# A change to a kernel

A Trainium2 kernel in raw Bass. Each change is traced through the code before it is run; then its result is given, and at the end why.

## The inputs

From the reference program:

~~~python
kernel_name = 'mk_pixart_seq_d4_seqx_r8_6cc8f3'
~~~

The reference program's inputs, by name, type and shape:

~~~text
x: float32 [32, 100, 128]
cond_1024: float32 [32, 128]
ctx_1024: float32 [32, 1444, 128]
L0_xcond_W_mod: float32 [128, 768]
L0_xcond_b_mod: float32 [768]
L0_xcond_W_qkv: float32 [128, 384]
L0_xcond_b_qkv: float32 [384]
L0_xcond_W_proj: float32 [128, 128]
L0_xcond_b_proj: float32 [128]
L0_xcond_W_qc: float32 [128, 128]
L0_xcond_b_qc: float32 [128]
L0_xcond_W_kvc: float32 [128, 256]
L0_xcond_b_kvc: float32 [256]
L0_xcond_W_cproj: float32 [128, 128]
L0_xcond_b_cproj: float32 [128]
L0_xcond_W_mlp1: float32 [128, 512]
L0_xcond_b_mlp1: float32 [512]
L0_xcond_W_mlp2: float32 [512, 128]
L0_xcond_b_mlp2: float32 [128]
L1_xcond_ln1_g: float32 [128]
L1_xcond_ln1_b: float32 [128]
L1_xcond_aff1_w: float32 [128, 256]
L1_xcond_aff1_b: float32 [256]
L1_xcond_ln2_g: float32 [128]
L1_xcond_ln2_b: float32 [128]
L1_xcond_aff2_w: float32 [128, 256]
L1_xcond_aff2_b: float32 [256]
L1_xcond_sa_qw: float32 [128, 128]
L1_xcond_sa_qb: float32 [128]
L1_xcond_sa_kw: float32 [128, 128]
L1_xcond_sa_kb: float32 [128]
L1_xcond_sa_vw: float32 [128, 128]
L1_xcond_sa_vb: float32 [128]
L1_xcond_sa_ow: float32 [128, 128]
L1_xcond_sa_ob: float32 [128]
L1_xcond_ca_qw: float32 [128, 128]
L1_xcond_ca_qb: float32 [128]
L1_xcond_ca_kw: float32 [128, 128]
L1_xcond_ca_kb: float32 [128]
L1_xcond_ca_vw: float32 [128, 128]
L1_xcond_ca_vb: float32 [128]
L1_xcond_ca_ow: float32 [128, 128]
L1_xcond_ca_ob: float32 [128]
L1_xcond_ffn_w1: float32 [128, 512]
L1_xcond_ffn_b1: float32 [512]
L1_xcond_ffn_w2: float32 [512, 128]
L1_xcond_ffn_b2: float32 [128]
L2_xcond_ln_gamma: float32 [128]
L2_xcond_ln_beta: float32 [128]
L2_xcond_Wq: float32 [128, 128]
L2_xcond_Wk: float32 [128, 128]
L2_xcond_Wv: float32 [128, 128]
L2_xcond_router_W: float32 [384, 3]
L2_xcond_router_b: float32 [3]
L2_xcond_e_w1: float32 [3, 384, 256]
L2_xcond_e_b1: float32 [3, 256]
L2_xcond_e_w2: float32 [3, 256, 128]
L2_xcond_e_b2: float32 [3, 128]
L2_xcond_gate_w1: float32 [384, 128]
L2_xcond_gate_b1: float32 [128]
L2_xcond_gate_w2: float32 [128, 128]
L2_xcond_gate_b2: float32 [128]
L2_xcond_out_w: float32 [128, 128]
L2_xcond_out_b: float32 [128]
L3_xcond_adaln_w: float32 [128, 768]
L3_xcond_adaln_b: float32 [768]
L3_xcond_qkv_w: float32 [128, 384]
L3_xcond_qkv_b: float32 [384]
L3_xcond_sa_proj_w: float32 [128, 128]
L3_xcond_sa_proj_b: float32 [128]
L3_xcond_q_w: float32 [128, 128]
L3_xcond_q_b: float32 [128]
L3_xcond_kv_w: float32 [128, 256]
L3_xcond_kv_b: float32 [256]
L3_xcond_ca_proj_w: float32 [128, 128]
L3_xcond_ca_proj_b: float32 [128]
L3_xcond_fc1_w: float32 [128, 512]
L3_xcond_fc1_b: float32 [512]
L3_xcond_fc2_w: float32 [512, 128]
L3_xcond_fc2_b: float32 [128]
~~~

## The kernel

This version passes the check below. Parts that the changes do not touch are left out, as marked.

~~~python
import concourse.bass as bass
from concourse import mybir
from contextlib import ExitStack
F32 = mybir.dt.float32
BF16 = mybir.dt.bfloat16
ACT = mybir.ActivationFunctionType
ALU = mybir.AluOpType
AX = mybir.AxisListType
P = 128
B = 32
N = 100
S = 1444
T = B * N
HEADS = 16
HD = P // HEADS
CH = 4 * N
NCH = T // CH
BANK = 512
KTS = [min(128, S - k) for k in range(0, S, 128)]
PAIRS = HEADS // 2
# ... lines 21 to 23 left out
SROWS = 16 * SLOTS
MROWS = 6
ROWS = SROWS + MROWS
VW = HD + 1
# ... lines 28 to 49 left out
def tok(buf, c, n=CH):
    return buf[:, bass.ds(c * n, n)]
def bank(g, c):
    return g.ps[:, bass.ds(c * BANK, CH)]
# ... lines 54 to 57 left out
def batches_of(c):
    return [c * (CH // N) + j for j in range(CH // N)]
def pe_linear(g, pe, weights, sources, ready, per, free, full):
    for c in chunks(pe):
        if ready is not None:
            pe.wait_ge(ready, per * (c + 1))
        if free is not None:
            pe.wait_ge(free, c + 1)
        for k, (w, src) in enumerate(zip(weights, sources)):
            ins = g.nc.tensor.matmul(bank(g, c), w, src(c), start=(k == 0), stop=(k == len(weights) - 1))
        ins.then_inc(full, 1)
# ... lines 69 to 76 left out
def pe_variance(g, pe, sq, squared, var_full):
    for c in chunks(pe):
        pe.wait_ge(squared, c + 1)
        ins = g.nc.tensor.matmul(g.ps[0:NCH, 0:CH], g.colsel[:, c, :], tok(sq, c), start=(c == 0), stop=(c == NCH - 1))
# ... lines 81 to 108 left out
        g.nc.scalar.activation(tok(xn, b, N), tok(xn, b, N), ACT.Identity, bias=add[:, bass.ds(b, 1)]).then_inc(modulated, 1)
# ... lines 110 to 118 left out
        return bank(g, c) if c in self.banked else tok(self.f, c)
# ... lines 120 to 146 left out
    for c, before in zip(copied + [None], [None] + copied):
# ... lines 148 to 179 left out
def setup_phase(g, x, cond):
    nc = g.nc
    with ExitStack() as st:
        sem = Sems(g, st)
        xin = st.enter_context(nc.sbuf_tensor("xin", [N, B, P], F32))
        cin = st.enter_context(nc.sbuf_tensor("cin", [B, P], F32))
        loaded, cleared, diag, consts = sem("x_loaded"), sem("cleared"), sem("diagonal"), sem("constants")
        turned, copied, cturned, ctanh, ccopied = sem("x_turned"), sem("x_copied"), sem("cond_turned"), sem("cond_tanh"), sem("cond_copied")
        PER = 4
        with nc.Block() as block:
            @block.sync
            def _(sp):
                sp.dma_start(xin[:, :, :], x.rearrange("b n p -> n b p")).then_inc(loaded, 16)
                sp.dma_start(cin[:, :], cond).then_inc(loaded, 16)
            @block.gpsimd
            def _(pool):
                nc.gpsimd.memset(g.ident[:, :], 0.0).then_inc(cleared, 1)
                pool.wait_ge(cleared, 1)
                nc.gpsimd.affine_select(out=g.ident[:, :], in_=g.ident[:, :], compare_op=ALU.not_equal, fill=1.0,
                                        base=0, pattern=[[-1, P]], channel_multiplier=1).then_inc(diag, 1)
                nc.gpsimd.memset(g.meaner[:, :], 1.0 / P).then_inc(consts, 1)
                nc.gpsimd.memset(g.colsel[:, :, :], 0.0).then_inc(cleared, 1)
                pool.wait_ge(cleared, 2)
                for c in range(NCH):
                    nc.gpsimd.memset(g.colsel[:, c, c:c + 1], 1.0 / P).then_inc(consts, 1)
                nc.gpsimd.memset(g.zero[:, :], 0.0).then_inc(consts, 1)
                nc.gpsimd.memset(g.eps6[:, :], 1e-6).then_inc(consts, 1)
            @block.tensor
            def _(pe):
                pe.wait_ge(diag, 1)
                pe.wait_ge(loaded, 32)
                nc.tensor.transpose(g.ps[:, 7 * BANK:7 * BANK + B], cin[:, :], g.ident[0:B, 0:B]).then_inc(cturned, 1)
                pe.wait_ge(ccopied, 1)
                for b in range(B):
                    at = (b // PER) * BANK + (b % PER) * N
                    nc.tensor.transpose(g.ps[:, at:at + N], xin[:, b, :], g.ident[0:N, 0:N]).then_inc(turned, 1)
            @block.vector
            def _(dve):
                dve.wait_ge(diag, 1)
                for c in range(NCH):
                    nc.vector.tensor_copy(g.densel[:, c, :].rearrange("p (h d) -> p h d", d=HD),
                                          g.ident[:, :].rearrange("p (h d) -> p h d", d=HD)[:, :, c:c + 1].to_broadcast([P, HEADS, HD])).then_inc(consts, 1)
                dve.wait_ge(cturned, 1)
                nc.vector.tensor_copy(g.condT[:, :], g.ps[:, 7 * BANK:7 * BANK + B]).then_inc(ccopied, 1)
                dve.wait_ge(ctanh, 1)
                nc.vector.tensor_scalar(g.csilu[:, :], g.csilu[:, :], 0.5, 0.5, ALU.mult, ALU.add).then_inc(ccopied, 1)
                dve.wait_ge(ccopied, 2)
                nc.vector.tensor_tensor(g.csilu[:, :], g.csilu[:, :], g.condT[:, :], ALU.mult).then_inc(ccopied, 1)
                for c in chunks(dve):
                    dve.wait_ge(turned, PER * (c + 1))
                    nc.vector.tensor_copy(tok(g.xT, c), bank(g, c)).then_inc(copied, 1)
            @block.scalar
            def _(act):
                act.wait_ge(ccopied, 1)
                nc.scalar.activation(g.csilu[:, :], g.condT[:, :], ACT.Tanh, scale=0.5).then_inc(ctanh, 1)
def load_phase(g, loads, mods, clear_stacks=False):
    nc = g.nc
    with ExitStack() as st:
        sem = Sems(g, st)
        loaded, full, ready, stacks_set = sem("weights_loaded"), sem("mod_full"), sem("mod_ready"), sem("stacks_set")
# ... lines 240 to 248 stand in the diff
                for i, (out, w, src, bias, one) in enumerate(mods):
                    nc.tensor.matmul(g.ps[:, i * BANK:i * BANK + B], w, src, start=True, stop=True).then_inc(full, 1)
            @block.gpsimd
            def _(pool):
                if clear_stacks:
                    nc.gpsimd.memset(g.kst[1][:, :, 0:2 * CH], 0.0).then_inc(stacks_set, 1)
            @block.vector
            def _(dve):
                if clear_stacks:
                    nc.vector.memset(g.kst[0][SROWS:ROWS, :, 0:LAG * CH], 1.0).then_inc(stacks_set, 1)
                    nc.vector.memset(g.kst[2][:, :, 0:2 * CH], 0.0).then_inc(stacks_set, 1)
                dve.wait_ge(loaded, 16 * len(loads))
                for i, (out, w, src, bias, one) in enumerate(mods):
                    dve.wait_ge(full, i + 1)
                    nc.vector.tensor_scalar(out, g.ps[:, i * BANK:i * BANK + B], bias, 1.0 if one else 0.0,
                                            ALU.add, ALU.add).then_inc(ready, 1)
def permute_phase(g, sb, weights, biases):
# ... lines 266 to 268 left out
    src = lambda w: w.rearrange("p (e j d) -> p e d j", e=2, d=HD)
    with ExitStack() as st:
        sem = Sems(g, st)
        perm_ready, turned, copied = sem("perm_ready"), sem("bias_turned"), sem("permuted")
        with nc.Block() as block:
            @block.vector
            def _(dve):
                nc.vector.tensor_copy(out(perm), src(g.ident[:, :])).then_inc(perm_ready, 1)
                nc.vector.tensor_copy(out(wq), src(weights[0])).then_inc(copied, 1)
                nc.vector.tensor_copy(out(wk), src(weights[1])).then_inc(copied, 1)
                dve.wait_ge(turned, 1)
                nc.vector.tensor_copy(b2[:, :], g.ps[:, 0:2]).then_inc(copied, 1)
            @block.tensor
            def _(pe):
                pe.wait_ge(perm_ready, 1)
                nc.tensor.matmul(g.ps[:, 0:1], perm[:, :], biases[0], start=True, stop=True)
                nc.tensor.matmul(g.ps[:, 1:2], perm[:, :], biases[1], start=True, stop=True).then_inc(turned, 1)
# ... lines 286 to 289 left out
        sem = Sems(g, st)
# ... lines 291 to 293 left out
            def _(dve):
                n = 0
                for gamma, beta, ln_g, ln_b in pairs:
                    nc.vector.scalar_tensor_tensor(out=beta, in0=gamma, scalar=ln_b, in1=beta,
                                                   op0=ALU.mult, op1=ALU.add).then_inc(done, 1)
                    n += 1
                    dve.wait_ge(done, n)
                    nc.vector.tensor_scalar(gamma, gamma, ln_g, None, ALU.mult).then_inc(done, 1)
                    n += 1
def project_phase(g, src, xn, eps, mod, projections, residual=None, norm=True, attn=None):
    nc = g.nc
    with ExitStack() as st:
        sem = Sems(g, st)
        sq = st.enter_context(nc.sbuf_tensor(f"sq{g.serial}", [P, T], F32))
        npart = len(projections)
        parts = [st.enter_context(nc.sbuf_tensor(f"parts{g.serial}_{i}", [P, 3, T], BF16)) for i in range(npart)]
        A = attention_close_sems(sem) if attn else None
        centered, squared, std_ready, rstd_ready = sem("centered"), sem("squared"), sem("std_ready"), sem("rstd_ready")
        mean_full, var_full, var_read = sem("mean_full"), sem("var_full"), sem("var_read")
        spread, normed, scaled, modulated = sem("spread"), sem("normed"), sem("scaled"), sem("modulated")
# ... lines 314 to 323 left out
        with nc.Block() as block:
            @block.tensor
            def _(pe):
                if attn:
                    pe_attention_close(g, pe, attn, A)
                free = A.bank_read if attn else None
                if norm:
                    pe_linear(g, pe, [g.meaner[:, :]], [src_tok], x_ready, x_per, free, mean_full)
                    pe_variance(g, pe, sq, squared, var_full)
                    pe_spread_rstd(g, pe, rstd_ready, spread)
                    free = None
                for i, (w, bias, dram, scale) in enumerate(projections):
                    pe_linear(g, pe, [w], [lambda c: tok(xin, c)], xin_ready, xin_per, free, full[i])
                    free = splits[i].f_ready
# ... lines 338 to 351 left out
            def _(act):
                if attn:
                    act_attention_close(g, act, attn, A, sq)
                if norm:
                    act_square(g, act, xn, sq, centered, squared)
                    act_std(g, act, var_read, std_ready)
                    if mod:
                        act_shift(g, act, xn, mod[1], scaled, modulated)
                for i in range(npart):
                    act_split(g, act, splits[i])
            @block.gpsimd
            def _(pool):
                for i in range(npart):
                    pool_split(g, pool, splits[i])
            @block.sync
            def _(sp):
                for i, (w, bias, dram, scale) in enumerate(projections):
                    if dram is g.qx:
                        sp_queries_out(g, sp, parts[i], splits[i], stored[i])
                    else:
                        sp_parts_out(g, sp, parts[i], dram, splits[i], stored[i])
# ... lines 373 to 405 left out
        g.nc.scalar.activation(tok(g.oT, c), tok(g.oT, c), ACT.Identity, bias=attn["vb"]).then_inc(A.o_ready, 1)
# ... lines 407 to 410 left out
        g.nc.scalar.activation(tok(moved, c), bank(g, c), ACT.Identity, bias=attn["b"]).then_inc(A.bank_read, 1)
def mlp_phase(g, attn, eps, mod, w1, b1, w2, b2, gelu, gate):
    nc = g.nc
    with ExitStack() as st:
        sem = Sems(g, st)
        xn = st.enter_context(nc.sbuf_tensor(f"xn{g.serial}", [P, T], F32))
        sq = st.enter_context(nc.sbuf_tensor(f"sq{g.serial}", [P, T], F32))
# ... lines 418 to 420 left out
        A = attention_close_sems(sem)
# ... lines 422 to 427 left out
        with nc.Block() as block:
            @block.tensor
            def _(pe):
                pe_attention_close(g, pe, attn, A)
                pe_linear(g, pe, [g.meaner[:, :]], [lambda c: tok(g.xT, c)], *A.x(attn), A.bank_read, mean_full)
                pe_variance(g, pe, sq, squared, var_full)
                pe_spread_rstd(g, pe, rstd_ready, spread)
                free = None
                for m in range(4):
                    pe_linear(g, pe, [w1(m)], [lambda c: tok(xn, c)], modulated, 4, free, h_full[m])
                    free = h_ready[m]
                pe_linear(g, pe, [w2(m) for m in range(4)], [(lambda c, h=h: tok(h, c)) for h in hidden],
                          h_ready[3], 1, None, y_full)
# ... lines 441 to 475 left out
def self_attention_phase(g, wv, xn):
    nc, ps = g.nc, g.ps
    GB, G = CH // N, NCH
    H = 2 * GB
    MT = GB * HEADS // 4
# ... lines 481 to 483 left out
    ST_BANK, O_BANKS, M_BANK = 0, (4 * BANK, 7 * BANK), 5 * BANK
    V_BANK = M_BANK + BANK
    with ExitStack() as st:
        sem = Sems(g, st)
        sb = lambda name, shape, dt=F32: st.enter_context(nc.sbuf_tensor(f"{name}_{g.serial}", shape, dt))
# ... lines 489 to 493 left out
        probs = [sb(f"probs{s}", [P, 8 * N]) for s in range(2)]
# ... lines 495 to 530 left out
        def pe_turn_max(k):
            wait(g.pe, m_read, MT * (k.b + 1))
            for bb in range(GB):
                ins = nc.tensor.transpose(ps[0:HEADS, M_BANK + N * bb:M_BANK + N * bb + N], maxima[:, bb, :], g.ident[0:N, 0:N])
            ins.then_inc(m_full, 1)
# ... lines 536 to 549 left out
        def pe_values(k, n):
# ... lines 551 to 557 left out
            for i in range(8):
# ... lines 559 to 561 left out
                ins = nc.tensor.matmul(ps[q:q + VW, o:o + N], vals[s][:, bb, h, :], probs[hf][0:N, N * i:N * i + N],
# ... lines 563 to 583 left out
        def act_group(k3, k2=None):
            before = Batch(0, k3.b - 1, LAG) if k3.b else None
            for n in range(H):
# ... lines 587 to 589 left out
                src = ps[0:N, (2 * hf) * BANK:(2 * hf + 2) * BANK].rearrange("p (k n) -> p k n", k=2)[:, :, 0:CH]
# ... lines 591 to 642 left out
        def sp_stacks(k):
            b, s, r, sp = k.b, k.s, k.r, g.sp
            wait(sp, st_full, H * (b - LAG + 1))
            for slot, part in enumerate(Q_PARTS):
                for e in range(2):
                    src = g.qscr[:, part, bass.ds(b * CH, CH)].rearrange("(j q) n -> q j n", q=16)[8 * e:8 * e + 8]
                    at = 16 * slot + 8 * e
                    sp.dma_start(queries[s][at:at + 8, :, CH * e:CH * e + CH], src).then_inc(q_loaded[s], 16)
            for slot, part in enumerate(K_PARTS):
                src = g.kall[:, part, bass.ds(b * CH, CH)].rearrange("(j q) n -> q j n", q=16)
# ... lines 653 to 698 left out
            def _(act):
                g.act = act
                act.wait_ge(set_up, SET_UP)
                act_values(known(0))
                act_group(known(0), known(1))
                for i in range(loops):
                    for u in range(1, LAG + 1):
                        act_group(at(i, u), at(i, u + 1))
                act_group(known(G - 1))
                act_out(known(G - 1))
                act_back(known(G - 1))
# ... lines 710 to 724 left out
            def _(pool):
                g.pool = pool
                for b in range(LAG):
                    pool_tokens(known(b))
                for b in range(LAG, G):
                    pool_tokens(known(b))
# ... lines 731 to 746 left out
class Slot:
# ... lines 748 to 750 left out
    def k(self, ahead):
        u = self.u + ahead
        if not self.looped and not 0 <= u < B:
            return None
        return Batch(self.i, u, self.lag)
def ring_tables(kt_tiles, skips):
    place, at = {}, 0
    order = []
    for kt, tiles in enumerate(kt_tiles):
# ... lines 760 to 769 left out
        i = same.index(tile)
        older[tile] = [(t, 0) for t in reversed(same[:i])] + [(t, -1) for t in reversed(same)]
    return place, older
def cross_attention_phase(g, wk, kb, wv, context):
    nc, ps = g.nc, g.ps
    kts = KTS
    KT = len(kts)
    H2 = 2 * KT
    widths, starts = [482, 482, 480], [0, 482, 964]
    MT = HEADS * 3
# ... lines 780 to 801 stand in the diff
        sem = Sems(g, st)
        sb = lambda name, shape, dt=F32: st.enter_context(nc.sbuf_tensor(f"{name}_{g.serial}", shape, dt))
        vals = [sb(f"vals{s}", [P, KT, HEADS, VW]) for s in range(LAG)]
        probs = [[sb(f"probs{i}{hf}", [P, 8 * N]) for hf in range(2)] for i in range(2)]
        spare = sb("spare", [1, 2])
        osb = [sb(f"osb{s}", [P, CH]) for s in range(LAG)]
        maxima = sb("maxima", [N, MT])
        rowmax = sb("rowmax", [N, HEADS])
        nparts = sb("nparts", [HEADS, 3, N], BF16)
        if kept:
            turned = [sb(f"ctxT{s}", [P, S]) for s in range(LAG)]
        else:
            ctok = [sb(f"ctok{s}", [P, KT, P]) for s in range(LAG)]
            turned = [sb("ctxT", [P, S])] * LAG
        kf = sb("kf", [P, S])
        parts = sb("kparts", [P, 3, S], BF16)
        if normed:
            stats = sb("stats", [P, KT, 6])
            meanvar = sb("meanvar", [P, KT, 2])
            rstd = sb("rstd", [P, KT])
# ... lines 822 to 837 left out
        def max_tile(slot, x):
            return (slot.k(1), x + MAX_A) if x < MT - MAX_A else (slot.k(2), x - (MT - MAX_A))
        def prep_batch(slot, name):
            return slot.k(2) if name[0] == "V" else slot.k(3)
        def pe_ring_free(slot, tile):
            for t, back in older[tile]:
                if t == "turn":
# ... lines 845 to 858 left out
        def pe_prep(slot, name):
# ... lines 860 to 865 left out
            if name[0] == "T":
# ... lines 867 to 871 left out
                for q, kt in enumerate(range(4 * i, 4 * i + 4)):
                    n = kts[kt]
                    ins = nc.tensor.transpose(ps[:, at + 128 * q:at + 128 * q + n], ctok[s][0:n, kt, :], g.ident[0:n, 0:n])
            elif name[0] == "K":
# ... lines 876 to 881 left out
                ins = nc.tensor.matmul(ps[:, at:at + w], wk, turned[s][:, a:a + w], start=True, stop=True)
            else:
                if i == 0 and not kept:
                    wait(g.pe, p_read, S1 * b + PREP_INDEX["T2"] + 1)
                for q, kt in enumerate(range(4 * i, 4 * i + 4)):
                    n = kts[kt]
                    ins = nc.tensor.matmul(ps[0:n, at + 128 * q:at + 128 * q + 128], turned[s][:, 128 * kt:128 * kt + n], wv,
# ... lines 889 to 904 left out
        def pe_turn_max(slot):
            k = slot.k(1)
            if k is None:
                return
            wait(g.pe, rowmax_ready, k.b + 1)
            pe_ring_free(slot, "turn")
            at = bank_of("turn")
            nc.tensor.transpose(ps[0:HEADS, at:at + N], rowmax[:, :], g.ident[0:N, 0:N]).then_inc(t_full, 1)
        def pe_scores(k, n):
# ... lines 914 to 918 left out
            for jj in range(4):
                o = ST_BANK + (2 * hf + jj // 2) * BANK + 2 * N * (jj % 2)
                ins = nc.tensor.matmul(ps[0:kts[kt], o:o + 2 * N], g.kst[s][0:KROWS, 4 * hf + jj, 128 * kt:128 * kt + kts[kt]],
                                       g.qst[s][0:KROWS, 4 * hf + jj, :], start=True, stop=True)
            ins.then_inc(st_full, 1)
        def pe_values(k, kt):
            b, s, r = k.b, k.s, k.r
            if kt == 0:
                wait(g.pe, o_read, b)
                wait(g.pe, p_read, S1 * b + PREP_INDEX["V2"] + 1)
            wait(g.pe, exp_done, H2 * b + 2 * kt + 2)
            for hf in range(2):
                for e in range(2):
                    for jj in range(4):
                        h, q = 8 * e + 4 * hf + jj, 32 * jj
                        o = O_BANK + N * (2 * e + hf)
                        ins = nc.tensor.matmul(ps[q:q + VW, o:o + N], vals[s][:, kt, h, :],
                                               probs[kt % 2][hf][:, N * (2 * jj + e):N * (2 * jj + e) + N],
                                               start=(kt == 0 and hf == 0 and e == 0), stop=(kt == KT - 1),
                                               skip_group_check=True)
            ins.then_inc(pv_done, 1)
        def pe_slot(slot):
            k, before = slot.k(0), slot.k(-1)
            for kt in range(KT):
# ... lines 943 to 952 stand in the diff
                    pe_values(before, KT - 1)
                if kt and k is not None:
# ... lines 955 to 960 stand in the diff
                return
            b, s, r = k.b, k.s, k.r
            act = g.act
            wait(act, p_full, S1 * b + PREP_INDEX[name] + 1)
            at = bank_of(name)
            if name[0] == "T":
                a = BANK * i
                w = min(BANK, S - a)
                if i == 0 and not normed:
                    wait(act, ctx_kept, 16 * b)
                nc.scalar.activation(turned[s][:, a:a + w], ps[:, at:at + w], ACT.Copy).then_inc(p_read, 1)
            elif name[0] == "K":
                if i == 0:
                    wait(act, parts_ready, len(CUTS) * b)
                a = BANK * i
                w = min(BANK, S - a)
                nc.scalar.activation(kf[:, a:a + w], ps[:, at:at + w], ACT.Identity, bias=kb).then_inc(p_read, 1)
            else:
                k0 = 4 * i
                if i == 0:
                    wait(act, pv_done, KT * (b - LAG + 1))
                full = 4 if i < 2 else 3
                ins = nc.scalar.activation(vals[s][:, k0:k0 + full, :, 0:HD],
                                           ps[:, at:at + 128 * full].rearrange("p (k h d) -> p k h d", k=full, h=HEADS),
                                           ACT.Copy)
                if i == 2:
                    n = kts[-1]
                    ins = nc.scalar.activation(vals[s][0:n, KT - 1, :, 0:HD],
                                               ps[0:n, at + 384:at + 512].rearrange("p (h d) -> p h d", h=HEADS),
                                               ACT.Copy)
                ins.then_inc(p_read, 1)
        def act_ctx_std(k):
            wait(g.act, aggregated, KT * (k.b + 1))
            nc.scalar.activation(rstd[:, :], meanvar[:, :, 1], ACT.Sqrt, bias=g.eps6[:, 0:1]).then_inc(ctx_std, 1)
        def act_exp(k, n):
# ... lines 996 to 998 left out
            wait(act, st_full, H2 * b + n + 1)
            wait(act, pv_done, KT * b + kt - 1)
            src = ps[0:kts[kt], (2 * hf) * BANK:(2 * hf + 2) * BANK].rearrange("p (k n) -> p k n", k=2)[:, :, 0:CH]
            nc.scalar.activation(probs[kt % 2][hf][0:kts[kt], :].rearrange("p (k n) -> p k n", k=2), src, ACT.Exp).then_inc(exp_done, 1)
        def act_slot(slot):
            k, k4 = slot.k(0), slot.k(4)
            for kt in range(KT):
                if k is not None:
                    act_exp(k, 2 * kt)
# ... lines 1008 to 1014 stand in the diff
                wait(g.dve, ctx_loaded[k.s], 32 * (k.r + 1))
                wait(g.dve, aggregated, KT * k.b)
            n = kts[kt]
            nc.vector.bn_stats(stats[0:n, kt, :], ctok[k.s][0:n, kt, :]).then_inc(stats_done, 1)
        def dve_aggregate(k):
            wait(g.dve, ctx_ready, 4 * k.b)
            wait(g.dve, stats_done, KT * (k.b + 1))
            nc.vector.memset(spare[0:1, 0:1], 0.0)
            for kt, n in enumerate(kts):
# ... lines 1024 to 1027 left out
        def dve_max(slot, x):
# ... lines 1029 to 1032 left out
            wait(dve, m_full, MT * k.b + t + 1)
# ... lines 1034 to 1039 left out
        def dve_rowmax(k):
            dve = g.dve
            wait(dve, m_read, MT * (k.b + 1))
# ... lines 1043 to 1045 left out
        def dve_negmax(k):
            b, dve = k.b, g.dve
            at = bank_of("turn")
# ... lines 1049 to 1058 left out
            wait(dve, neg_steps, 4 * b + 3)
            nc.vector.tensor_tensor(nparts[:, 2, :], rest, nparts[:, 1, :], ALU.subtract).then_inc(neg_steps, 1)
        def dve_out(k):
            wait(g.dve, pv_done, KT * (k.b + 1))
            nc.vector.tensor_copy(osb[k.s][:, :], ps[:, O_BANK:O_BANK + CH]).then_inc(o_read, 1)
        def dve_slot(slot):
            before, k1, k4 = slot.k(-1), slot.k(1), slot.k(4)
            for x in range(MT):
                dve_max(slot, x)
                if x == 2 and before is not None:
# ... lines 1069 to 1082 stand in the diff
        def pool_norm(k):
            b, s, r = k.b, k.s, k.r
            pool = g.pool
            wait(pool, rstd_done, b + 1)
            last, n = KT - 1, kts[-1]
            for step, (column, op) in enumerate(((meanvar[:, :, 0:1], ALU.subtract), (rstd[:, :].unsqueeze(2), ALU.mult))):
                if step:
                    wait(pool, ctx_ready, 4 * b + 2)
                nc.gpsimd.tensor_tensor(ctok[s][:, 0:last, :], ctok[s][:, 0:last, :],
                                        column[:, 0:last, :].to_broadcast([P, last, P]), op).then_inc(ctx_ready, 1)
                nc.gpsimd.tensor_tensor(ctok[s][0:n, last, :], ctok[s][0:n, last, :],
                                        column[0:n, last, :].to_broadcast([n, P]), op).then_inc(ctx_ready, 1)
        def pool_split_keys(k):
# ... lines 1096 to 1099 left out
            for i, (a, z) in enumerate(CUTS):
                wait(pool, p_read, S1 * b + PREP_INDEX["K0"] + (i + 1 if len(CUTS) == 3 else 3))
                done = 3 * (len(CUTS) * b + i)
# ... lines 1103 to 1109 left out
        def pool_slot(slot):
            k3, k4 = slot.k(3), slot.k(4)
            if k3 is not None:
                pool_split_keys(k3)
            if normed and k4 is not None:
                pool_norm(k4)
        def sp_load_ctx(k):
# ... lines 1117 to 1123 left out
            full = KT - 1
            sp.dma_start(ctok[s][:, 0:full, :], g.ctx[bass.ds(b, 1), 0:128 * full, :].rearrange("a (k p) c -> p (a k) c", p=P)).then_inc(ctx_loaded[s], 16)
            sp.dma_start(ctok[s][0:kts[-1], full, :], g.ctx[bass.ds(b, 1), 128 * full:S, :].rearrange("a p c -> p (a c)")).then_inc(ctx_loaded[s], 16)
        def sp_stacks(k):
# ... lines 1128 to 1133 left out
            for e in range(2):
                for part, (first, copies) in enumerate(Q_SLOTS):
                    src = g.qx[b // per, e, part].rearrange("(d j) n -> d j n", j=PAIRS)[:, :, N * (b % per):N * (b % per) + N]
# ... lines 1137 to 1158 left out
        def sp_out(k):
# ... lines 1160 to 1164 left out
            src = g.oscr[s].rearrange("(c r) (a n) -> a c r n", r=32, n=N)
# ... lines 1166 to 1188 left out
            def _(pe):
                g.pe = pe
                pe.wait_ge(ones, set_up)
                for b in range(-3, 1):
                    pe_slot(known(b))
                for i in range(loops):
                    for u in range(1, LAG + 1):
                        pe_slot(looped(i, u))
                for b in range(LAG * loops + 1, B):
                    pe_slot(known(b))
                pe_values(known(B - 1).k(0), KT - 1)
# ... lines 1200 to 1277 left out
def l2_query_phase(g, nx, u, gamma, beta, eps, wq, wkT):
    nc = g.nc
    with ExitStack() as st:
        sem = Sems(g, st)
        sq = st.enter_context(nc.sbuf_tensor(f"sq{g.serial}", [P, T], F32))
# ... lines 1283 to 1288 left out
            def _(pe):
                pe_linear(g, pe, [g.meaner[:, :]], [lambda c: tok(g.xT, c)], None, 1, None, mean_full)
                pe_variance(g, pe, sq, squared, var_full)
                pe_spread_rstd(g, pe, rstd_ready, spread)
                pe_linear(g, pe, [wq], [lambda c: tok(nx, c)], affine, 1, None, q_full)
                pe_linear(g, pe, [wkT], [lambda c: tok(sq, c)], q_read, 1, q_read, u_full)
            @block.vector
            def _(dve):
                dve_center(g, dve, g.xT, nx, mean_full, centered)
                dve_rstd(g, dve, eps, var_full, var_read, std_ready, rstd_ready)
                for c in chunks(dve):
                    dve.wait_ge(spread, c + 1)
                    nc.vector.scalar_tensor_tensor(out=tok(nx, c), in0=tok(nx, c), scalar=gamma, in1=bank(g, c),
                                                   op0=ALU.mult, op1=ALU.mult).then_inc(scaled, 1)
# ... lines 1303 to 1315 left out
def l2_attention_phase(g, u):
    nc, ps = g.nc, g.ps
    kts = KTS
    full = len(kts) - 1
    P_BANK, E_BANK = 5 * BANK, 7 * BANK
    with ExitStack() as st:
        sem = Sems(g, st)
        sb = lambda name, shape, dt=F32: st.enter_context(nc.sbuf_tensor(f"{name}_{g.serial}", shape, dt))
# ... lines 1324 to 1341 left out
        def pe_scores(pe, k):
# ... lines 1343 to 1346 left out
            for t in range(3):
                a = BANK * t
                w = min(BANK, S - a)
                ins = nc.tensor.matmul(ps[0:N, a:a + w], ub[s][:, :], ctxT[s][:, a:a + w], start=True, stop=True)
            ins.then_inc(s_full, 1)
        def pe_turn_weights(pe, k, t):
# ... lines 1353 to 1356 left out
            for i, kt in enumerate(range(4 * t, 4 * t + 4)):
                o = P_BANK + BANK * (t % 2) + N * i
                n = kts[kt]
                ins = nc.tensor.transpose(ps[0:n, o:o + N], pq[s][:, 128 * kt:128 * kt + n], g.ident[0:N, 0:N])
            ins.then_inc(p_full, 1)
        def pe_evidence(pe, k):
# ... lines 1363 to 1366 left out
            for kt, n in enumerate(kts):
                ins = nc.tensor.matmul(ps[:, E_BANK:E_BANK + N], ctok[s][0:n, kt, :], pT[s][0:n, kt, :],
# ... lines 1369 to 1388 left out
        def dve_evidence(dve, k):
            b, s, r = k.b, k.s, k.r
            for t in range(3):
# ... lines 1392 to 1394 left out
                src = ps[:, P_BANK + BANK * (t % 2):P_BANK + BANK * (t % 2) + CH].rearrange("p (k n) -> p k n", n=N)
                if t < 2:
                    ins = nc.vector.tensor_copy(pT[s][:, 4 * t:4 * t + 4, :], src)
                else:
                    nc.vector.tensor_copy(pT[s][:, 4 * t:4 * t + 3, :], src[:, 0:3, :])
                    ins = nc.vector.tensor_copy(pT[s][0:kts[-1], full, :], src[0:kts[-1], 3, :])
# ... lines 1401 to 1412 left out
        with nc.Block() as block:
            @block.sync
            def _(sp):
                for b in range(LAG):
                    sp_load(sp, known(b))
                for i in range(loops):
                    for u in range(LAG):
                        sp_load(sp, at(i, u + LAG))
                for b in range(LAG * (loops + 1), B):
                    sp_load(sp, known(b))
            @block.gpsimd
            def _(pool):
                pool_query(pool, known(0))
                pool_query(pool, known(1))
                for i in range(loops + 1):
                    for u in range(LAG):
                        pool_query(pool, at(i, u + 2))
            @block.tensor
            def _(pe):
                for b in range(2):
                    pe_scores(pe, known(b))
                for b in range(B):
                    k, k2 = known(b), known(b + 2) if b + 2 < B else None
                    for t in range(2):
                        pe_turn_weights(pe, k, t)
                    if k2 is not None:
                        pe_scores(pe, k2)
                    pe_turn_weights(pe, k, 2)
                    pe_evidence(pe, k)
            @block.scalar
            def _(act):
                act_scores(act, known(0))
                act_scores(act, known(1))
                act_scores(act, known(2))
                for i in range(loops):
                    for u in range(1, LAG + 1):
                        act_scores(act, at(i, u + 2))
                for b in range(LAG * loops + 3, B):
                    act_scores(act, known(b))
            @block.vector
            def _(dve):
                def dve_batch(k, k1, k2):
# ... lines 1455 to 1457 left out
                    if k1 is not None:
                        dve_normalize_weights(dve, k1)
# ... lines 1460 to 1464 left out
                for i in range(loops):
                    for u in range(1, LAG + 1):
                        dve_batch(at(i, u), at(i, u + 1), at(i, u + 2))
                for b in range(LAG * loops + 1, B):
                    dve_batch(known(b), known(b + 1) if b + 1 < B else None, known(b + 2) if b + 2 < B else None)
def l2_experts_phase(g, nx, w):
    nc = g.nc
    E = 3
    with ExitStack() as st:
        sem = Sems(g, st)
# ... lines 1475 to 1483 stand in the diff
        exped, sum1, sum2, inv, weights = sem("router_exp"), sem("router_sum1"), sem("router_sum2"), sem("router_inv"), sem("router_weights")
        h_full = [[sem(f"hidden_full{e}{r}") for r in range(2)] for e in range(E)]
        h_read = [[sem(f"hidden_read{e}{r}") for r in range(2)] for e in range(E)]
        y_full, y_read, added = ([sem(f"expert_{n}{e}") for e in range(E)] for n in ("full", "read", "added"))
        g1_full, g1_read, g2_full, g2_read = sem("gate1_full"), sem("gate1_read"), sem("gate2_full"), sem("gate2_read")
        o_full, o_read, x_done = sem("delta_full"), sem("delta_read"), sem("x_done")
# ... lines 1490 to 1518 stand in the diff
                        nc.scalar.activation(tok(probs[e], c), tok(probs[e], c), ACT.Exp).then_inc(exped, 1)
                for e in range(E):
                    for r, h in enumerate((h0, h1)):
                        for c in chunks(act):
# ... lines 1523 to 1537 stand in the diff
                for c in chunks(dve):
                    dve.wait_ge(r_read[1], c + 1)
                    nc.vector.tensor_tensor(tok(top, c), tok(probs[0], c), tok(probs[1], c), ALU.max).then_inc(top1, 1)
                for c in chunks(dve):
                    dve.wait_ge(r_read[2], c + 1)
                    dve.wait_ge(top1, c + 1)
                    nc.vector.tensor_tensor(tok(top, c), tok(top, c), tok(probs[2], c), ALU.max).then_inc(top2, 1)
                for c in chunks(dve):
                    dve.wait_ge(top2, c + 1)
                    for e in range(E):
                        nc.vector.tensor_tensor(tok(probs[e], c), tok(probs[e], c), tok(top, c), ALU.subtract).then_inc(less, 1)
                for c in chunks(dve):
                    dve.wait_ge(exped, E * (c + 1))
                    nc.vector.tensor_tensor(tok(top, c), tok(probs[0], c), tok(probs[1], c), ALU.add).then_inc(sum1, 1)
                for c in chunks(dve):
                    dve.wait_ge(sum1, c + 1)
                    nc.vector.tensor_tensor(tok(top, c), tok(top, c), tok(probs[2], c), ALU.add).then_inc(sum2, 1)
# ... lines 1555 to 1557 left out
                for c in chunks(dve):
                    dve.wait_ge(inv, c + 1)
                    for e in range(E):
                        nc.vector.tensor_tensor(tok(probs[e], c), tok(probs[e], c), tok(top, c), ALU.mult).then_inc(weights, 1)
                for e in range(E):
                    for c in chunks(dve):
                        dve.wait_ge(y_full[e], c + 1)
                        dve.wait_ge(weights, E * (c + 1))
                        if e > 1:
                            dve.wait_ge(added[e - 1], c + 1)
                        nc.vector.scalar_tensor_tensor(out=tok(routed if e == 0 else term, c), in0=bank(g, c),
                                                       scalar=w["b2"][:, e:e + 1], in1=tok(probs[e], c),
                                                       op0=ALU.add, op1=ALU.mult).then_inc(y_read[e], 1)
                for c in chunks(dve):
                    dve.wait_ge(o_full, c + 1)
                    dve.wait_ge(added[E - 1], c + 1)
                    nc.vector.scalar_tensor_tensor(out=tok(term, c), in0=bank(g, c), scalar=w["ob"], in1=tok(h1, c),
                                                   op0=ALU.add, op1=ALU.mult).then_inc(o_read, 1)
                for c in chunks(dve):
                    dve.wait_ge(o_read, c + 1)
                    nc.vector.tensor_tensor(tok(g.xT, c), tok(g.xT, c), tok(term, c), ALU.add).then_inc(x_done, 1)
            @block.gpsimd
            def _(pool):
                for e in range(1, E):
                    for c in chunks(pool):
                        pool.wait_ge(y_read[e], c + 1)
                        nc.gpsimd.tensor_tensor(tok(routed, c), tok(routed, c), tok(term, c), ALU.add).then_inc(added[e], 1)
# ... lines 1585 to 1588 left out
        sem = Sems(g, st)
# ... lines 1590 to 1593 left out
            def _(pe):
                for b in range(B):
                    nc.tensor.transpose(g.ps[0:N, b * P:b * P + P], g.xT[:, b * N:b * N + N], g.ident[:, :]).then_inc(turned, 1)
            @block.vector
            def _(dve):
                for c in range(NCH):
                    dve.wait_ge(turned, PER * (c + 1))
                    nc.vector.tensor_copy(xout[:, PER * c:PER * c + PER, :],
                                          g.ps[0:N, c * BANK:c * BANK + BANK].rearrange("p (b f) -> p b f", f=P)).then_inc(copied, 1)
            @block.sync
            def _(sp):
                for c in range(NCH):
                    sp.wait_ge(copied, c + 1)
                    sp.dma_start(out[PER * c:PER * c + PER, :, :].rearrange("b n p -> n b p"),
                                 xout[:, PER * c:PER * c + PER, :]).then_inc(stored, 16)
                sp.wait_ge(stored, 16 * NCH)
def weight(w):
    return w.rearrange("(k p) m -> p k m", p=P)
def stack_scope(g, stack):
    nc = g.nc
    g.serial += 1
    g.kst = [stack.enter_context(nc.sbuf_tensor(f"kst{s}_{g.serial}", [P, PAIRS, S], BF16)) for s in range(LAG)]
    g.qst = [stack.enter_context(nc.sbuf_tensor(f"qst{s}_{g.serial}", [P, PAIRS, 2 * N], BF16)) for s in range(LAG)]
def transformer_layer(g, a, pre, names, eps, l1):
    nc = g.nc
    with ExitStack() as st:
        g.serial += 1
        sb = lambda name, shape: st.enter_context(nc.sbuf_tensor(f"{name}_{pre}", shape, F32))
        stack_scope(g, st)
        loads = []
# ... lines 1624 to 1628 left out
        if l1:
            get = lambda n: a[f"L1_xcond_{n}"]
# ... lines 1631 to 1636 left out
            w1, b1 = load("w1", get("ffn_w1"), [P, 4 * P]), load("b1", row(get("ffn_b1")), [P, 4])
# ... lines 1638 to 1645 left out
        else:
            get = lambda n: a[f"{pre}_xcond_{names[n]}"]
# ... lines 1648 to 1656 left out
            w1, b1 = load("w1", get("w1"), [P, 4 * P]), load("b1", row(get("b1")), [P, 4])
# ... lines 1658 to 1662 left out
        load_phase(g, loads, mods, clear_stacks=True)
# ... lines 1664 to 1668 left out
        with nc.sbuf_tensor(f"xn_{pre}", [P, T], F32) as xn:
# ... lines 1670 to 1672 left out
        with nc.sbuf_tensor(f"xn2_{pre}", [P, T], F32) as xn:
# ... lines 1674 to 1677 left out
def router_layer(g, a):
    nc = g.nc
    get = lambda n: a[f"L2_xcond_{n}"]
    with ExitStack() as st:
        sb = lambda name, shape: st.enter_context(nc.sbuf_tensor(f"{name}_L2", shape, F32))
        loads = []
# ... lines 1684 to 1690 left out
        router = load("router", weight(get("router_W")), [P, 3, 3])
        rb = load("rb", get("router_b").rearrange("(a e) -> a e", a=1).to_broadcast([P, 3]), [P, 3])
        w1 = load("ew1", get("e_w1").rearrange("e (k p) r -> p (e k) r", p=P), [P, 9, 2 * P])
        b1 = load("eb1", get("e_b1").rearrange("e (r p) -> p (e r)", p=P), [P, 6])
        w2 = load("ew2", get("e_w2").rearrange("e (k p) h -> p (e k) h", p=P), [P, 6, P])
        b2 = load("eb2", get("e_b2").rearrange("e p -> p e"), [P, 3])
        g1, gb1 = load("g1", weight(get("gate_w1")), [P, 3, P]), load("gb1", row(get("gate_b1")), [P, 1])
# ... lines 1698 to 1705 left out
                def _(pe):
                    nc.tensor.transpose(g.ps[:, 0:P], wk[:, :], g.ident[:, :]).then_inc(turned, 1)
                @block.vector
                def _(dve):
                    dve.wait_ge(turned, 1)
                    nc.vector.tensor_copy(wkT[:, :], g.ps[:, 0:P]).then_inc(copied, 1)
        nx = sb("nx", [P, T])
# ... lines 1713 to 1715 left out
        l2_experts_phase(g, nx, dict(wv=wv[:, :], ev=u, router=router, rb=rb, w1=w1[:].rearrange("p (e k) r -> p e k r", e=3),
                                     b1=b1, w2=w2[:].rearrange("p (e k) r -> p e k r", e=3), b2=b2, g1=g1, gb1=gb1[:, 0:1],
                                     g2=g2[:, :], gb2=gb2[:, 0:1], out=ow[:, :], ob=ob[:, 0:1]))
def program(nc, a, out, layers=(0, 1, 2, 3)):
    g = Ctx()
    g.nc, g.serial = nc, 0
    g.ctx = a["ctx_1024"]
    g.qscr = nc.dram_tensor("q_parts", (P, 3, T), BF16).ap()
    g.kall = nc.dram_tensor("k_parts", (P, 3, T), BF16).ap()
    g.qx = nc.dram_tensor("cross_q_parts", (NCH, 2, PARTS, HALF, CH), BF16).ap()
    g.ctxT = nc.dram_tensor("ctx_turned", (B, P, S), F32).ap()
# ... lines 1727 to 1729 left out
    g.oscr = [nc.dram_tensor(f"o_sums{s}", (P, CH), F32).ap() for s in range(LAG)]
    with ExitStack() as st:
        sb = lambda name, shape: st.enter_context(nc.sbuf_tensor(name, shape, F32))
        g.ps = st.enter_context(nc.psum_tensor("ps", [P, 8 * BANK], F32))
# ... lines 1734 to 1738 left out
        g.condT, g.csilu = sb("condT", [P, B]), sb("csilu", [P, B])
# ... lines 1740 to 1768 left out
~~~

## The check

Each version is built for the chip and then run in the instruction-level simulator with its race detector on. The run must end, and the outputs must be finite and agree with the reference within bounds. A version can fail by a data race, a semaphore race, a deadlock, NaN or inf, wrong values, a read of memory that it has not written, or a refusal by the build. The simulator fills memory that was never written with NaN and refuses most reads of bytes that still belong to an earlier tile.

## Change 1, to the kernel above

~~~diff
--- before.py
+++ after.py
@@ -240,9 +240,13 @@
         with nc.Block() as block:
             @block.sync
             def _(sp):
-                for dst, src in loads:
+                for dst, src in loads[0::2]:
                     sp.dma_start(dst, src, allow_slow_non_contiguous=True).then_inc(loaded, 16)
                 sp.wait_ge(loaded, 16 * len(loads))
+            @block.scalar
+            def _(act):
+                for dst, src in loads[1::2]:
+                    act.dma_start(dst, src, allow_slow_non_contiguous=True).then_inc(loaded, 16)
             @block.tensor
             def _(pe):
                 pe.wait_ge(loaded, 16 * len(loads))
@@ -780,22 +784,21 @@
     MAX_A = 16
     normed, kept = context == "normed", context == "kept"
     S1 = 6 if kept else 9
-    CUTS = [(0, BANK), (BANK, 2 * BANK), (2 * BANK, S)]
+    CUTS = [(0, S)] if normed else [(0, BANK), (BANK, 2 * BANK), (2 * BANK, S)]
     ST_BANK, O_BANK, RING = 0, 4 * BANK, 5 * BANK
-    TURN_KT = 9
-    STD_KT = 6
+    TURN_KT = 8
     QHALF, KROWS = HALF, P
     K_RUNS = ((0, 3), (3, 2), (5, 1))
     KW = 16 * 2 * len(K_RUNS)
     Q_SLOTS = ((0, 3), (3, 2), (5, 1))
     if kept:
-        PREPS = {0: ("V0",), 2: ("V1",), 3: ("V2",), 5: ("K0",), 6: ("K1",), 8: ("K2",)}
+        PREPS = {0: ("V0",), 1: ("V1",), 3: ("V2",), 4: ("K0",), 6: ("K1",), 7: ("K2",)}
         PREP_INDEX = {"K0": 0, "K1": 1, "K2": 2, "V0": 3, "V1": 4, "V2": 5}
     else:
-        PREPS = {0: ("V0",), 1: ("V1",), 2: ("V2",), 3: ("T0",), 4: ("T1",), 5: ("T2",), 6: ("K0",), 7: ("K1",), 8: ("K2",)}
+        PREPS = {1: ("V0", "V1"), 2: ("V2", "T0"), 3: ("T1", "T2"), 4: ("K0",), 5: ("K1", "K2")}
         PREP_INDEX = {"T0": 0, "T1": 1, "T2": 2, "K0": 3, "K1": 4, "K2": 5, "V0": 6, "V1": 7, "V2": 8}
-    ring_of = lambda kt: (list(PREPS.get(kt, ())) + (["turn"] if kt == TURN_KT else [])
-                          + [4 * kt, 4 * kt + 1, 4 * kt + 2, 4 * kt + 3])
+    ring_of = lambda kt: ([4 * kt, 4 * kt + 1, 4 * kt + 2, 4 * kt + 3] + (["turn"] if kt == TURN_KT else [])
+                          + list(PREPS.get(kt, ())))
     place, older = ring_tables([ring_of(kt) for kt in range(KT)], skips=("turn", 46))
     bank_of = lambda tile: RING + BANK * (place[tile] % 3)
     with ExitStack() as st:
@@ -943,10 +946,6 @@
                 if k is not None:
                     pe_scores(k, 2 * kt)
                     pe_scores(k, 2 * kt + 1)
-                for name in PREPS.get(kt, ()):
-                    pe_prep(slot, name)
-                if kt == TURN_KT:
-                    pe_turn_max(slot)
                 pe_max(slot, 4 * kt)
                 pe_max(slot, 4 * kt + 1)
                 if kt == 0 and before is not None:
@@ -955,6 +954,10 @@
                     pe_values(k, kt - 1)
                 pe_max(slot, 4 * kt + 2)
                 pe_max(slot, 4 * kt + 3)
+                if kt == TURN_KT:
+                    pe_turn_max(slot)
+                for name in PREPS.get(kt, ()):
+                    pe_prep(slot, name)
         def act_prep(slot, name):
             k, i = prep_batch(slot, name), int(name[1])
             if k is None:
@@ -1008,7 +1011,7 @@
                     act_exp(k, 2 * kt + 1)
                 for name in PREPS.get(kt, ()):
                     act_prep(slot, name)
-                if kt == STD_KT and normed and k4 is not None:
+                if kt == KT - 2 and normed and k4 is not None:
                     act_ctx_std(k4)
         def dve_stats(k, kt):
             if kt == 0:
@@ -1069,14 +1072,14 @@
                     dve_out(before)
                 if x == MT - MAX_A - 1 and k1 is not None:
                     dve_rowmax(k1)
-                if x == 4 * TURN_KT and k1 is not None:
+                if x == 4 * TURN_KT + 3 and k1 is not None:
                     dve_negmax(k1)
                 if normed and k4 is not None:
                     if 4 <= x < 4 + KT:
                         dve_stats(k4, x - 4)
-                    if x == 4 * STD_KT - 4:
+                    if x == MT - 8:
                         dve_aggregate(k4)
-                    if x == 4 * STD_KT + 4:
+                    if x == MT - 3:
                         dve_ctx_rstd(k4)
         def pool_copy(out, src):
             return nc.gpsimd.tensor_tensor(out, src, g.zero[0:src.shape[0], 0:1].to_broadcast(list(src.shape)), ALU.add)
@@ -1475,9 +1478,13 @@
         sb = lambda name: st.enter_context(nc.sbuf_tensor(f"{name}_{g.serial}", [P, T], F32))
         probs = [sb(f"router{e}") for e in range(E)]
         top, h0, h1, routed, term = sb("top"), sb("h0"), sb("h1"), sb("routed"), sb("term")
+        shift = st.enter_context(nc.sbuf_tensor(f"anchor_shift{g.serial}", [P, 3 * E + 1, B], F32))
         ev = w["ev"]
-        anchor = lambda c: g.condT[:, bass.ds(c * 4, 4)].unsqueeze(2).to_broadcast([P, 4, N])
-        combined = [lambda c: tok(nx, c), lambda c: tok(ev, c), anchor]
+        combined = [lambda c: tok(nx, c), lambda c: tok(ev, c)]
+        of_anchor = ([(w["router"][:, 2, e:e + 1].to_broadcast([P, P]), w["rb"][:, e:e + 1]) for e in range(E)]
+                     + [(w["w1"][:, e, 2, P * r:P * r + P], w["b1"][:, 2 * e + r:2 * e + r + 1]) for e in range(E) for r in range(2)]
+                     + [(w["g1"][:, 2, :], w["gb1"])])
+        anchor_full, anchor_read = sem("anchor_full"), sem("anchor_read")
         ev_full, ev_read = sem("evidence_full"), sem("evidence_read")
         r_full, r_read = [sem(f"logits_full{e}") for e in range(E)], [sem(f"logits_read{e}") for e in range(E)]
         top1, top2, less = sem("top1"), sem("top2"), sem("logits_less_top")
@@ -1490,29 +1497,38 @@
         with nc.Block() as block:
             @block.tensor
             def _(pe):
+                for i, (wa, bias) in enumerate(of_anchor):
+                    nc.tensor.matmul(g.ps[:, B * i:B * i + B], wa, g.condT[:, :], start=True, stop=True).then_inc(anchor_full, 1)
+                pe.wait_ge(anchor_read, len(of_anchor))
                 pe_linear(g, pe, [w["wv"]], [lambda c: tok(g.oT, c)], None, 1, None, ev_full)
                 free = ev_read
                 for e in range(E):
-                    pe_linear(g, pe, [w["router"][:, k, e:e + 1].to_broadcast([P, P]) for k in range(3)], combined,
+                    pe_linear(g, pe, [w["router"][:, k, e:e + 1].to_broadcast([P, P]) for k in range(2)], combined,
                               ev_read, 1, free, r_full[e])
                     free = r_read[e]
                 for e in range(E):
                     for r in range(2):
-                        pe_linear(g, pe, [w["w1"][:, e, k, P * r:P * r + P] for k in range(3)], combined,
+                        pe_linear(g, pe, [w["w1"][:, e, k, P * r:P * r + P] for k in range(2)], combined,
                                   None, 1, free, h_full[e][r])
                         free = h_read[e][r]
                     pe_linear(g, pe, [w["w2"][:, e, r, :] for r in range(2)], [lambda c: tok(h0, c), lambda c: tok(h1, c)],
                               free, 1, None, y_full[e])
                     free = y_read[e]
-                pe_linear(g, pe, [w["g1"][:, k, :] for k in range(3)], combined, None, 1, free, g1_full)
+                pe_linear(g, pe, [w["g1"][:, k, :] for k in range(2)], combined, None, 1, free, g1_full)
                 pe_linear(g, pe, [w["g2"]], [lambda c: tok(h0, c)], g1_read, 1, None, g2_full)
                 pe_linear(g, pe, [w["out"]], [lambda c: tok(routed, c)], added[E - 1], 1, g2_read, o_full)
+            def act_shifted(out, c, func, i):
+                for j, b in enumerate(batches_of(c)):
+                    ins = nc.scalar.activation(tok(out, b, N), g.ps[:, c * BANK + N * j:c * BANK + N * j + N], func,
+                                               bias=shift[:, i, b:b + 1])
+                return ins
             @block.scalar
             def _(act):
+                act.wait_ge(anchor_read, len(of_anchor))
                 for e in range(E):
                     for c in chunks(act):
                         act.wait_ge(r_full[e], c + 1)
-                        nc.scalar.activation(tok(probs[e], c), bank(g, c), ACT.Identity, bias=w["rb"][:, e:e + 1]).then_inc(r_read[e], 1)
+                        act_shifted(probs[e], c, ACT.Identity, e).then_inc(r_read[e], 1)
                 for c in chunks(act):
                     act.wait_ge(less, E * (c + 1))
                     for e in range(E):
@@ -1523,15 +1539,18 @@
                             act.wait_ge(h_full[e][r], c + 1)
                             if e:
                                 act.wait_ge(y_full[e - 1], c + 1)
-                            nc.scalar.activation(tok(h, c), bank(g, c), ACT.Silu, bias=w["b1"][:, 2 * e + r:2 * e + r + 1]).then_inc(h_read[e][r], 1)
+                            act_shifted(h, c, ACT.Silu, E + 2 * e + r).then_inc(h_read[e][r], 1)
                 for c in chunks(act):
                     act.wait_ge(g1_full, c + 1)
-                    nc.scalar.activation(tok(h0, c), bank(g, c), ACT.Silu, bias=w["gb1"]).then_inc(g1_read, 1)
+                    act_shifted(h0, c, ACT.Silu, 3 * E).then_inc(g1_read, 1)
                 for c in chunks(act):
                     act.wait_ge(g2_full, c + 1)
                     nc.scalar.activation(tok(h1, c), bank(g, c), ACT.Sigmoid, bias=w["gb2"]).then_inc(g2_read, 1)
             @block.vector
             def _(dve):
+                dve.wait_ge(anchor_full, len(of_anchor))
+                for i, (wa, bias) in enumerate(of_anchor):
+                    nc.vector.tensor_scalar(shift[:, i, :], g.ps[:, B * i:B * i + B], bias, None, ALU.add).then_inc(anchor_read, 1)
                 for c in chunks(dve):
                     dve.wait_ge(ev_full, c + 1)
                     nc.vector.tensor_copy(tok(ev, c), bank(g, c)).then_inc(ev_read, 1)
~~~

### Trace

1. Hunks in order.
- H1, `load_phase`: even loads stay on SP, odd loads move to the ACT queue; semaphore `loaded`.
- H2, cross attention constants: `CUTS` is one cut when normed, `TURN_KT` 9 to 8, `STD_KT` removed, `PREPS` moved, `ring_of` puts max tiles first; ring banks 5 to 7.
- H3/H4, `pe_slot`: turn and preps move behind the four `pe_max` calls.
- H5, `act_slot`: `act_ctx_std` at `kt == KT - 2`.
- H6, `dve_slot`: `dve_negmax` at x = 35, `dve_aggregate` at x = 40, `dve_ctx_rstd` at x = 45.
- H7, experts: new SBUF `shift` [128, 10, 32], `of_anchor`, semaphores `anchor_full`, `anchor_read`.
- H8, PE: ten anchor matmuls into PSUM columns 0 to 319; linears contract over two blocks.
- H8/H9, ACT: `act_shifted`, four activations per chunk with bias from `shift`.
- H9, DVE: ten `tensor_scalar` writes of `shift`.

2. H1. Can a partial count satisfy a wait on `loaded`? SP, PE and DVE each wait for `16 * len(loads)`, the total over both queues. The Trainium skill, "DMA: Bandwidth & Descriptors", says ACT issues hardware-descriptor DMAs like SP, and that shared semaphores mislead at partial counts; only the full total is waited on here. Destinations differ per load. Closed by `pe.wait_ge(loaded, 16 * len(loads))`.

3. Constants. S = 1444 = 11·128 + 36, so KT = 12; MT = 48 = 4·KT, matching tiles 0 to 47. `MT - MAX_A` = 32: x < 32 is batch k(1), tile x + 16; x ≥ 32 is batch k(2), tile x − 32. `dve_rowmax(k1)` stays at x = 31.

4. Turn at kt 8: a cycle between PE and DVE? PE issues max 32 to 35, then `pe_turn_max` waits `rowmax_ready, k.b + 1`. DVE gives it after `dve_max(31)`, which needs only PE's kt 7. DVE then runs max 32 to 35 and, at `x == 4 * TURN_KT + 3` = 35, `dve_negmax`, which reads the turn bank. PE's max 35 reuses the bank of max 32 (or its neighbour under the skips), which DVE reads before x = 35. The tile that follows the turn in its bank lies among 36 to 38, issued after the turn. Each wait points backwards in both programs, so no cycle.

5. Ring order. `ring_of` lists max tiles, turn, preps; the new `pe_slot` issues max tiles, turn, preps. The two agree, and both tables come from `ring_tables`. Ring length not kept: 48 + 1 + 9 = 58 tiles and two skips, as before; kept 55 and two, as before. The handling of skips (lines 760 to 769) and the body of `pe_ring_free` are left out.

6. `p_full`/`p_read` counts. Per batch the index order is T0..T2, K0..K2, V0..V2. Slot j does V of batch j+2, then T and K of batch j+3. New order not kept: V0, V1 (kt 1), V2, T0 (kt 2), T1, T2 (kt 3), K0 (kt 4), K1, K2 (kt 5). First slot −3: V of batch −1 is None, T0..K2 of batch 0 give counts 1 to 6. Slot −2: V of batch 0 gives 7 to 9, T0 of batch 1 gives 10 = `S1 * 1 + 0 + 1`. Slot 29: V of batch 31 gives 286 to 288 = 9·32. Kept: V0, V1, V2, K0, K1, K2 at kt 0, 1, 3, 4, 6, 7, the same sequence as before. Counts hold.

7. Two preps per kt: does PE block on ACT while ACT blocks on PE? At kt 1 the tail is max 7, V0, V1; max 8, 9 of kt 2 reuse banks of max 7 and V0. `act_prep` V0 runs after the exps of kt 1 and waits `pv_done, KT * (b - LAG + 1)` with b = j+2. For LAG = 3 (three `g.kst` are indexed) that is all values of batch j−1, which PE issues at kt 0 through `pe_values(before, KT - 1)`. ACT's exp of kt 2 waits `pv_done, KT * b + 1`, that is `pe_values(k, 0)` at PE's kt 1, issued before the preps. PE's `pe_values(k, 1)` needs only exps of kt 1. ACT's T0 waits `ctx_kept, 16 * b`, K0 waits `parts_ready, len(CUTS) * b`, both work of the previous slot's batch. Nothing waits forwards.

8. Normed chain, later than before. Stats for k4 run at x = 4 to 15, aggregate at x = 40, `act_ctx_std` after the exps of kt 10, `dve_ctx_rstd` at x = 45. DVE at 40 needs PE's max 40, first half of kt 10, which needs no ACT work beyond kt 9. PE's `pe_values(k, 9)` needs exps of kt 9. ACT's kt 10 exps need `pe_values(k, 8)` at kt 9. So ACT reaches std, aggregate arrives, and DVE's x = 45 is met. PE's kt 11 values need exps of kt 10, issued ahead of the std wait. `dve_aggregate` waits `ctx_ready, 4 * k.b`, `pool_norm` of the previous slot. PE uses the normed `ctok` at T0, kt 2 of the next slot; that wait is in left-out lines. No cycle appears in the printed lines.

9. `CUTS` of length 1. `pool_split_keys` waits `PREP_INDEX["K0"] + (i + 1 if len(CUTS) == 3 else 3)` = 9b + 6, the copy of K2, so all of `kf` is written before the single cut (0, 1444). `done` and the K0 wait scale by `len(CUTS)`. The SP wait on `parts_ready` is left out.

10. Anchor matmuls. `of_anchor` has 3 + 6 + 1 = 10 entries; outputs `B * i` to `B * i + 32`, last 288 to 319, all bank 0. Each is one matmul with start and stop; by the Trainium skill, "PSUM — Partial Sum Buffer", a first matmul clears bits and keeps data, so earlier results survive. DVE waits `anchor_full, 10` before any read, so no bank collision with PE. PE then waits `anchor_read, 10` before the `wv` linear overwrites bank 0. `g.condT` is written in `setup_phase`; the broadcast weight is the form of `k = 2` with the weight as stationary operand, and the moving operand is now a plain [128, 32] SBUF tile. The DVE op has one PSUM input and a [P, 1] scalar: legal.

11. `shift`, the new name. DVE writes all ten rows, `shift[:, i, :]`, each incrementing `anchor_read`; ACT opens with `act.wait_ge(anchor_read, len(of_anchor))`. Indices: router e → 0 to 2; expert `E + 2 * e + r` → 3 to 8, matching list order; gate `3 * E` = 9. Values: W₂ᵀ·cond + bias per batch equals the dropped third block, since the old anchor repeated `condT[:, 4c + j]` over 100 tokens. Chunk 7, j = 3: b = 31, PSUM 3584 + 300 to 3984, tokens 3100 to 3199. Growth is 1280 bytes per partition; eight [P, T] tiles plus xT and oT are near 128 KB plus weights, and the full total cannot be formed.

12. Only the fourth activation of `act_shifted` increments. Does it cover the first three? The same PSUM page states ScalarE's queue is strict FIFO and an engine-attached increment fires on completion; the four write disjoint columns. Counts stay one per chunk, so `r_read`, `h_read`, `g1_read` waits of c + 1 hold. The overwrite of `h0` at g1: `g1_full` follows `free = y_read[2]`, after `y_full[2]`. `chunks` is left out; were c symbolic on ACT, the plain PSUM slice would concern the builder, which the printed lines do not decide.

13. Weighing. No certain fault follows from the printed lines. Possible ones, in order: a build refusal of the sliced PSUM operand, then a wait mismatch in unseen ring or cut code. The riskiest new access is the reuse of bank 0 after the anchor products, closed by `pe.wait_ge(anchor_read, len(of_anchor))`. The version is expected to pass.

Verdict before the run: it passes the check (chance of passing: 76 in 100).

### Result

The version passed the check. It also gave the right result on a Trainium2 chip.

## Why change 1 passed

A near version failed with a data race:

~~~text
PsumBankConflict: PSUM bank conflict (core 0): DVE READ(ps) and the earlier PE WRITE(ps) both use PSUM bank 0, partitions 0-31, and nothing orders them: the earlier instruction is PE instruction #27306 and engine DVE is only synchronized with PE instructions through #27297.
Prior Instruction I-58968 :  PE Matmult out=[dt.float32@ps_set+288:[[4096, 128], [1, 32]]] in=[dt.float32@condT_set:[[32, 128], [1, 32]], dt.float32@g1_L2_set+256:[[384, 128], [1, 128]]] start_tensor_calc=True stop_tensor_calc=True tile_size=(128, 128) tile_position=(0, 0)  update:S[anchor_full_372]++1
[cut]
~~~

From that version to this one:

~~~diff
--- before.py
+++ after.py
@@ -1549,6 +1549,6 @@
             @block.vector
             def _(dve):
+                dve.wait_ge(anchor_full, len(of_anchor))
                 for i, (wa, bias) in enumerate(of_anchor):
-                    dve.wait_ge(anchor_full, i + 1)
                     nc.vector.tensor_scalar(shift[:, i, :], g.ps[:, B * i:B * i + B], bias, None, ALU.add).then_inc(anchor_read, 1)
                 for c in chunks(dve):
~~~

The tightest place is PSUM bank 0 in `l2_experts_phase`. The ten anchor matmuls write `g.ps[:, B * i:B * i + B]`, columns 0 to 319, all in one bank of 512, and VectorE reads them back into `shift`. The Trainium skill, "PSUM — Partial Sum Buffer", states the deciding rule: two engines on one bank and quadrant collide even at different addresses, so the guard goes by bank. `dve.wait_ge(anchor_full, len(of_anchor))` before the loop holds every read until all ten matmuls have completed; `pe.wait_ge(anchor_read, len(of_anchor))` then holds the `wv` linear off the bank until all ten reads are done.

The near version waited `anchor_full, i + 1` inside the loop. Its message names the write as I-58968, output `ps_set+288`, operands `condT_set` and `g1_L2_set+256`: 288 = 32·9, the tenth matmul. It puts VectorE in step with PE only through #27297 against #27306; nine apart fits the wait for 1, so the read is likely i = 0, columns 0 to 31. The columns are disjoint and the bank is shared; message and skill page agree. No run of that version on the chip is shown.

The trace in hindsight. Step 10 decided it: "DVE waits `anchor_full, 10` before any read, so no bank collision with PE", the line the near version lacks. Step 13 put a build refusal first among possible faults and called the reuse of bank 0 after the anchor products the riskiest new access; the near run failed on the reads against the anchor matmuls. Steps 4, 5, 8, 9 and 12 rested on left-out lines (`ring_tables` skips, `pe_ring_free`, the T0 wait, SP's wait on `parts_ready`, `chunks`); step 7 inferred LAG = 3. The pass settles the feared build refusal of the sliced PSUM operand, the unseen ring and cut waits, and the SBUF space left unsummed in step 11.

To carry over. When a change packs several small matmul outputs into one PSUM bank and quadrant in raw Bass, check that the reading engine waits for the last matmul that PE issues there before PE itself waits for the read, not only for the one whose columns it reads, and that the next matmul into that bank and quadrant waits for the last read.
